# A change to a kernel

A Trainium2 kernel in Tile for eight cores. Each change is traced through the code before it is run; then its result is given, and at the end why.

## The inputs

From the reference program:

~~~python
kernel_name = 'mk_sandwich_d1_jaxref_r8_2ba04a'
~~~

The reference program's inputs, by name, type and shape, before any split over the cores:

~~~text
L0_attn_x: bfloat16 [4, 256, 512]
L0_attn_wq: bfloat16 [512, 512]
L0_attn_wk: bfloat16 [512, 128]
L0_attn_wv: bfloat16 [512, 128]
L0_attn_wo: bfloat16 [512, 512]
L0_ffn_W_base: bfloat16 [512, 512]
L0_ffn_b_base: bfloat16 [512]
L0_ffn_W_gate: bfloat16 [8, 512]
L0_ffn_A: bfloat16 [8, 16, 512]
L0_ffn_B: bfloat16 [8, 512, 16]
~~~

## The kernel

This version passes the check below.

~~~python
import numpy as np
import ml_dtypes
import concourse.bass as bass
from concourse import mybir
from concourse.libnrt import PhysicalAddress, get_dma_mask_from_physical, logical_to_physical_core_id
BF = mybir.dt.bfloat16
F32 = mybir.dt.float32
ALU = mybir.AluOpType
ACT = mybir.ActivationFunctionType
AX = mybir.AxisListType
EPS = 1e-5
NEG = -1e30
P = 128
def input_shard_spec():
    return {"L0_attn_x": (("core_a", "core_b"), None, None)}
def _rope_np():
    freqs = 1.0 / 10000.0 ** (np.arange(0, 16, 2, dtype=np.float32) / 16)
    ang = np.outer(np.arange(256, dtype=np.float32), freqs)
    return np.cos(ang), np.sin(ang)
def _tables():
    cos, sin = _rope_np()
    d = np.arange(P) % 16
    C = cos[:, d // 2].T
    S = sin[:, d // 2].T
    perm = np.zeros((P, 2, 2, P), np.float32)
    for g in range(2):
        for j in range(4):
            for u in range(2):
                for e in range(16):
                    row = 16 * (4 * g + j)
                    col = 32 * j + 16 * u + e
                    perm[row + e, g, 0, col] = 1.0
                    perm[row + (e ^ 1), g, 1, col] = -1.0 if e % 2 == 0 else 1.0
    shared = np.concatenate([C, S, perm.reshape(P, 512)], axis=1)
    sg = np.where(d % 2 == 0, -1.0, 1.0)[:, None]
    per = []
    for h in range(2):
        lo, hi = (0, 192) if h == 0 else (64, 128)
        toks = np.concatenate([np.arange(lo, lo + 64), np.arange(hi, hi + 64)])
        half = (np.arange(P) % 32) // 16
        csq = np.where(half[:, None] == 0, C[:, toks], sg * S[:, toks])
        key = np.arange(P)[:, None]
        mA = (key <= toks[None, :64]).astype(np.float32)
        mB = (key + 128 <= toks[None, 64:]).astype(np.float32)
        mq = np.where(np.arange(256)[None, :] <= toks[:, None], 0.0, NEG)
        per.append(np.concatenate([csq, mA, mB, mq], axis=1))
    bf = ml_dtypes.bfloat16
    return shared.astype(bf), np.concatenate(per, axis=0).astype(bf)
def kernel(tc, ins, outs):
    nc = tc.nc
    x, out = ins["L0_attn_x"], outs[0]
    sh_np, per_np = _tables()
    sh_d = nc.inline_tensor(sh_np, name="tab_shared")
    per_d = nc.inline_tensor(per_np, name="tab_per")
    with tc.sbuf_pool(name="w", bufs=1) as wp, tc.psum_pool(name="pp", bufs=2) as pp, \
            tc.psum_pool(name="po", bufs=1) as op_, tc.psum_pool(name="pm", bufs=2) as pm, \
            tc.manual_schedule():
        def sb(name, shape, dt=F32):
            return wp.tile(shape, dt, name=name)
        def pair():
            return pp.tile([P, 1024], F32, name="pair")
        def bank():
            return pm.tile([P, 512], F32, name="bank")
        def bankb():
            return bank()[:].bitcast(BF)
        nc.scalar.preload_act_table_set("natural_log_exp_and_others")
        xt = sb("xt", [P, 2, 512], BF)
        wq = sb("wq", [P, 4, 512], BF)
        wqs = ins["L0_attn_wq"][:, :].rearrange("(p k) n -> p k n", k=4)
        wk = sb("wk", [P, 4, 128], BF)
        wv = sb("wv", [P, 4, 128], BF)
        tab = sb("tab", [P, 1024], BF)
        ptab = sb("ptab", [P, 256], BF)
        nc.sync.dma_start(out=xt[:, 0, :], in_=x[0, 0:128, :])
        nc.scalar.dma_start(out=xt[:, 1, :], in_=x[0, 128:256, :])
        nc.sync.dma_start(out=wq[:, 0:2, :], in_=wqs[:, 0:2, :])
        nc.scalar.dma_start(out=wq[:, 2:4, :], in_=wqs[:, 2:4, :])
        nc.scalar.dma_start(out=wk[:], in_=ins["L0_attn_wk"][:, :].rearrange("(p k) n -> p k n", k=4))
        nc.scalar.dma_start(out=tab[:], in_=sh_d[:, :])
        hs = nc.sync.partition_id() % 2
        ha = nc.scalar.partition_id() % 2
        nc.sync.dma_start(out=ptab[:], in_=per_d[bass.ds(hs * 128, 128), 0:256])
        nc.sync.dma_start(out=wv[:], in_=ins["L0_attn_wv"][:, :].rearrange("(p k) n -> p k n", k=4))
        Ct, St = tab[:, 0:256], tab[:, 256:512]
        perm = tab[:, 512:1024].rearrange("p (g v c) -> p g v c", g=2, v=2)
        csq, mA, mB = ptab[:, 0:128], ptab[:, 128:192], ptab[:, 192:256]
        wo = sb("wo", [P, 4, 512], BF)
        nc.sync.dma_start(out=wo[:], in_=ins["L0_attn_wo"][:, :].rearrange("(c p) n -> p c n", p=P))
        xw = sb("xw", [P, 512], BF)
        nc.sync.dma_start(out=xw[0:64, :], in_=x[0, bass.ds(hs * 64, 64), :])
        nc.sync.dma_start(out=xw[64:128, :], in_=x[0, bass.ds(192 - hs * 64, 64), :])
        wb = sb("wb", [P, 4, 512], BF)
        nc.sync.dma_start(out=wb[:], in_=ins["L0_ffn_W_base"][:, :].rearrange("(k p) n -> p k n", p=P))
        aa = sb("aa", [P, 512], BF)
        nc.sync.dma_start(out=aa[:], in_=ins["L0_ffn_A"][:, :, :].rearrange("e r d -> (e r) d"))
        wg = sb("wg", [8, 512], BF)
        nc.sync.dma_start(out=wg[:], in_=ins["L0_ffn_W_gate"][:, :])
        bl = sb("bl", [P, 4, 8, 16], BF)
        for k in range(4):
            nc.sync.dma_start(out=bl[:, k, :, :], in_=ins["L0_ffn_B"][:, :, :].rearrange("e (k p) r -> k p e r", p=P)[k])
        bb = sb("bb", [P, 512], BF)
        nc.sync.dma_start(out=bb[:], in_=ins["L0_ffn_b_base"][:].unsqueeze(0).to_broadcast([P, 512]))
        wz = sb("wz", [P, 512], BF)
        nc.vector.memset(wz[:], 0.0)
        epst = sb("epst", [P, 1])
        nc.vector.memset(epst[:], EPS)
        ones = sb("ones", [P, 2], BF)
        nc.vector.memset(ones[:, 0:1], 1.0)
        nc.vector.memset(ones[:, 1:2], -1.0 / 512)
        ev = [sb(f"ev{r}", [P, 512], BF) for r in range(1, 8)]
        for e in ev:
            nc.vector.memset(e[:], 0.0)
        def dummies(n, m=512):
            t = bank()
            for _ in range(n):
                nc.tensor.matmul(t[:, 0:m], lhsT=wz[:, 0:128], rhs=wz[:, 0:m], start=True, stop=True)
        dummies(9)
        ident = sb("ident", [P, P], BF)
        nc.gpsimd.memset(ident[:], 0.0)
        nc.gpsimd.affine_select(out=ident[:], in_=ident[:], compare_op=ALU.not_equal, fill=1.0, base=0, pattern=[[-1, P]], channel_multiplier=1)
        tie = sb("tie", [P, 136], BF)
        nc.gpsimd.iota(tie[:, 128:136], pattern=[[-1, 8]], base=7, channel_multiplier=0, allow_small_or_imprecise_dtypes=True)
        nc.gpsimd.memset(tie[:, 0:128], 0.0)
        nc.gpsimd.tensor_scalar(out=tie[:], in0=tie[:], scalar1=2.0 ** -16, scalar2=0.0, op0=ALU.mult, op1=ALU.add)
        v1 = sb("v1", [P, 2, 8, 17], BF)
        nc.gpsimd.memset(v1[:, :, :, 16:17], 1.0)
        pB = sb("pB", [P, 4, 8, 128], BF)
        nc.gpsimd.memset(pB[:, :, :, 0:64], 0.0)
        with tc.collective(replica_groups=[list(range(8))], shared_outs=[e[:] for e in ev], sems=7) as cc:
            wqr = sb("wqr", [P, 4, 4, 8, 2, 16], BF)
            def qsrc(k):
                return wq[:, k, :].rearrange("p (a r d) -> p r a d", a=8, r=4)
            def swap(k):
                for b in range(2):
                    nc.scalar.copy(out=wqr[:, k, :, :, 1, :].rearrange("p r a (i b) -> p r a i b", b=2)[:, :, :, :, b],
                                   in_=qsrc(k).rearrange("p r a (i b) -> p r a i b", b=2)[:, :, :, :, 1 - b])
            for k in range(3):
                nc.gpsimd.tensor_copy(out=wqr[:, k, :, :, 0, :], in_=qsrc(k))
            mv1 = [sb(f"mv1{t}", [P, 2]) for t in range(2)]
            rs1 = [sb(f"rs1{t}", [P, 1]) for t in range(2)]
            xn = sb("xn", [P, 2, 512], BF)
            xv = xn[:].rearrange("p t (d k) -> p t k d", k=4)
            xnT = sb("xnT", [P, 4, 256], BF)
            xqT = sb("xqT", [P, 4, 128], BF)
            def stats(t):
                st = sb(f"st{t}", [P, 6])
                nc.vector.bn_stats(st[:], xt[:, t, :])
                nc.vector.bn_aggr(mv1[t][:], st[:])
                ln = sb(f"ln1{t}", [P, 1])
                nc.scalar.activation(out=ln[:], in_=mv1[t][:, 1:2], func=ACT.Ln, bias=epst[:], scale=1.0)
                nc.scalar.activation(out=rs1[t][:], in_=ln[:], func=ACT.Exp, scale=-0.5)
            def normx(t):
                nc.vector.tensor_scalar(out=xn[:, t, :], in0=xt[:, t, :], scalar1=mv1[t][:, 0:1], scalar2=rs1[t][:], op0=ALU.subtract, op1=ALU.mult)
            def tr(t):
                psb = bankb()[:, 0:512].rearrange("p (k n) -> p k n", k=4)
                for k in range(4):
                    nc.tensor.transpose(psb[:, k, :], xv[:, t, k, :], ident[:])
                nc.vector.tensor_copy(out=xnT[:, :, 128 * t:128 * (t + 1)], in_=psb)
                off = ha * 64 if t == 0 else 64 - ha * 64
                nc.scalar.copy(out=xqT[:, :, 64 * t:64 * t + 64], in_=psb[:, :, bass.ds(off, 64)])
            stats(0)
            swap(0)
            stats(1)
            normx(0)
            normx(1)
            swap(1)
            tr(0)
            nc.vector.tensor_copy(out=wqr[:, 3, :, :, 0, :], in_=qsrc(3))
            swap(2)
            tr(1)
            swap(3)
            kp = pair()
            for k in range(4):
                nc.tensor.matmul(kp[:, 0:256], lhsT=wk[:, k, :], rhs=xnT[:, k, :], start=(k == 0), stop=(k == 3))
            kC = sb("kC", [P, 256], BF)
            kS = sb("kS", [P, 256], BF)
            nc.vector.tensor_tensor(out=kC[:], in0=kp[:, 0:256], in1=Ct, op=ALU.mult)
            nc.vector.tensor_tensor(out=kS[:], in0=kp[:, 0:256], in1=St, op=ALU.mult)
            q32 = sb("q32", [P, 2, 4, 128], BF)
            k32 = sb("k32", [P, 2, 256], BF)
            qp = pair()
            def qproj(g):
                dst = qp[:, 512 * g:512 * g + 512].rearrange("p (r q) -> p r q", r=4)
                for r in range(4):
                    for k in range(4):
                        nc.tensor.matmul(dst[:, r, :], lhsT=wqr[:, k, r, 4 * g:4 * g + 4].rearrange("p j v d -> p (j v d)"), rhs=xqT[:, k, :], start=(k == 0), stop=(k == 3))
                nc.vector.tensor_tensor(out=q32[:, g, :, :], in0=dst, in1=csq.unsqueeze(1).to_broadcast([P, 4, 128]), op=ALU.mult)
            qproj(0)
            for g in range(2):
                o = kp[:, 512 + 256 * g:768 + 256 * g]
                nc.tensor.matmul(o, lhsT=perm[:, g, 0, :], rhs=kC[:], start=True, stop=False)
                nc.tensor.matmul(o, lhsT=perm[:, g, 1, :], rhs=kS[:], start=False, stop=True)
            nc.scalar.copy(out=k32[:], in_=kp[:, 512:1024].rearrange("p (g n) -> p g n", g=2))
            qproj(1)
            po = op_.tile([P, 1024], F32, name="po")
            pog = po[:].rearrange("p (g n) -> p g n", g=2)
            pA = sb("pA", [P, 4, 8, 128], BF)
            on = sb("on", [P, 2, 2, 128], BF)
            oT = sb("oT", [P, 4, 128], BF)
            rda = sb("rda", [P, 2, 2, 8])
            def sA(j, g, t):
                js = slice(32 * j, 32 * j + 32)
                nc.tensor.matmul(t[:, 512 * g:512 * g + 512], lhsT=k32[js, g, 0:128], rhs=q32[js, g, :, :], start=True, stop=True)
            def sB(i):
                t = pair()
                for g in range(2):
                    for jj in range(2):
                        j = 2 * i + jj
                        js = slice(32 * j, 32 * j + 32)
                        nc.tensor.matmul(t[:, 512 * jj + 256 * g:512 * jj + 256 * g + 256], lhsT=k32[js, g, 128:256], rhs=q32[js, g, :, 64:128], start=True, stop=True)
                return t
            def eA(j, t, gs=(0, 2)):
                n = gs[1] - gs[0]
                nc.scalar.activation(out=pA[:, j, 4 * gs[0]:4 * gs[1], :], in_=t[:, 512 * gs[0]:512 * gs[1]].rearrange("p (r q) -> p r q", q=128), func=ACT.Exp, scale=0.25)
                sl = pA[:, j, 4 * gs[0]:4 * gs[1], 0:64]
                nc.vector.tensor_tensor(out=sl, in0=sl, in1=mA.unsqueeze(1).to_broadcast([P, 4 * n, 64]), op=ALU.mult)
            def eB(i, t):
                dst = pB[:, 2 * i:2 * i + 2, :, 64:128].rearrange("p j h q -> p (j h) q")
                nc.scalar.activation(out=dst, in_=t[:].rearrange("p (h q) -> p h q", q=64), func=ACT.Exp, scale=0.25)
                nc.vector.tensor_tensor(out=dst, in0=dst, in1=mB.unsqueeze(1).to_broadcast([P, 16, 64]), op=ALU.mult)
            def av(j, gs=(0, 1)):
                for g in gs:
                    for r in range(4):
                        o = pog[:, g, 17 * (4 * j + r):17 * (4 * j + r) + 17]
                        nc.tensor.matmul(o, lhsT=pA[:, j, 4 * g + r, :], rhs=v1[:, 0, 4 * g + j, :], start=True, stop=False, skip_group_check=True)
                        nc.tensor.matmul(o, lhsT=pB[:, j, 4 * g + r, :], rhs=v1[:, 1, 4 * g + j, :], start=False, stop=True, skip_group_check=True)
            def flip(i):
                psb = bankb()[:, 0:256].rearrange("p (g q) -> p g q", g=2)
                for g in range(2):
                    nc.tensor.transpose(psb[:, g, :], on[:, g, i, :], ident[:])
                nc.vector.tensor_copy(out=oT[:].rearrange("p (g i) q -> p g i q", g=2)[:, :, i, :], in_=psb)
            def norm(i):
                src = pog[:, :, 136 * i:136 * i + 136].rearrange("p g (h e) -> p g h e", e=17)
                nc.vector.reciprocal(rda[:, i, :, :].unsqueeze(3), src[:, :, :, 16:17])
                nc.vector.tensor_tensor(out=on[:, :, i, :].rearrange("p g (h e) -> p g h e", e=16), in0=src[:, :, :, 0:16], in1=rda[:, i, :, :].unsqueeze(3).to_broadcast([P, 2, 8, 16]), op=ALU.mult)
                flip(i)
            wbc = sb("wbc", [P, 5, 512], BF)
            agT = sb("agT", [P, 4, 136], BF)
            wmu = sb("wmu", [P, 5])
            def wmean():
                t = bank()
                for dc in range(4):
                    for oc in range(4):
                        nc.tensor.matmul(t[:, dc:dc + 1], lhsT=wb[:, oc, 128 * dc:128 * dc + 128], rhs=ones[:, 1:2], start=(oc == 0), stop=(oc == 3))
                for k in range(4):
                    nc.tensor.matmul(t[:, 4:5], lhsT=bl[:, k, :, :].rearrange("p e r -> p (e r)"), rhs=ones[:, 1:2], start=(k == 0), stop=(k == 3))
                nc.vector.tensor_copy(out=wmu[:], in_=t[:, 0:5])
            def wT(dc):
                psb = bankb()[:, 0:512]
                for oc in range(4):
                    src = wb[:, oc, 128 * dc:128 * dc + 128] if dc < 4 else bl[:, oc, :, :].rearrange("p e r -> p (e r)")
                    nc.tensor.transpose(psb[:, 128 * oc:128 * oc + 128], src, ident[:])
                return psb
            def wTe(dc, psb, act=False):
                if act:
                    nc.scalar.activation(out=wbc[:, dc, :], in_=psb, func=ACT.Identity, bias=wmu[:, dc:dc + 1], scale=1.0)
                else:
                    nc.vector.tensor_scalar(out=wbc[:, dc, :], in0=psb, scalar1=wmu[:, dc:dc + 1], scalar2=None, op0=ALU.add)
            def agx():
                psb = bankb()[:, 0:544].rearrange("p (k n) -> p k n", k=4)
                for dc in range(4):
                    nc.tensor.transpose(psb[:, dc, 0:128], aa[:, 128 * dc:128 * dc + 128], ident[:])
                    nc.tensor.transpose(psb[:, dc, 128:136], wg[:, 128 * dc:128 * dc + 128], ident[0:8, 0:8])
                nc.vector.tensor_copy(out=agT[:], in_=psb)
            woc = sb("woc", [P, 4, 512], BF)
            wom = sb("wom", [P, 4])
            def pool_mean(dst, src, n, name):
                cur, w = src, 256
                while w >= 1:
                    nxt = sb(f"{name}{w}", [P, n, w])
                    nc.gpsimd.tensor_tensor(out=nxt[:], in0=cur[:, :, 0:w], in1=cur[:, :, w:2 * w], op=ALU.add)
                    cur, w = nxt, w // 2
                nc.gpsimd.tensor_scalar(out=dst, in0=cur[:, :, 0], scalar1=-1.0 / 512, scalar2=0.0, op0=ALU.mult, op1=ALU.add)
            pool_mean(wom[:], wo, 4, "wos")
            for c in range(4):
                nc.gpsimd.tensor_scalar(out=woc[:, c, :], in0=wo[:, c, :], scalar1=wom[:, c:c + 1], scalar2=1.0, op0=ALU.add, op1=ALU.mult)
            bsum = sb("bsum", [P, 1])
            pool_mean(bsum[:], bb[:].unsqueeze(1), 1, "bbs")
            bc = sb("bc", [P, 512], BF)
            nc.gpsimd.tensor_scalar(out=bc[:], in0=bb[:], scalar1=bsum[:], scalar2=1.0, op0=ALU.add, op1=ALU.mult)
            mvo = sb("mvo", [P, 2])
            xc = sb("xc", [P, 512])
            def own():
                sto = sb("sto", [P, 6])
                nc.vector.bn_stats(sto[:], xw[:])
                nc.vector.bn_aggr(mvo[:], sto[:])
                nc.vector.tensor_scalar(out=xc[:], in0=xw[:], scalar1=mvo[:, 0:1], scalar2=None, op0=ALU.subtract)
            t0, t1 = pair(), pair()
            sA(0, 0, t0)
            sA(0, 1, t0)
            sA(1, 0, t1)
            sA(1, 1, t1)
            vp = bank()
            for c in range(2):
                for k in range(4):
                    nc.tensor.matmul(vp[:, 128 * c:128 * c + 128], lhsT=xnT[:, k, 128 * c:128 * c + 128], rhs=wv[:, k, :], start=(k == 0), stop=(k == 3))
            eA(0, t0)
            nc.scalar.copy(out=v1[:, :, :, 0:16], in_=vp[:, 0:256].rearrange("p (c g d) -> p c g d", c=2, d=16))
            eA(1, t1)
            b0 = sB(0)
            agx()
            eB(0, b0)
            t2 = pair()
            sA(2, 0, t2)
            sA(2, 1, t2)
            own()
            eA(2, t2)
            b1 = sB(1)
            av(0)
            av(1)
            norm(0)
            eB(1, b1)
            t3 = pair()
            sA(3, 0, t3)
            sA(3, 1, t3)
            wmean()
            w0 = wT(0)
            wTe(0, w0)
            eA(3, t3, (0, 1))
            av(2)
            av(3, (0,))
            eA(3, t3, (1, 2))
            dummies(2)
            av(3, (1,))
            norm(1)
            flag = sb("flag", [1, 1], mybir.dt.int32)
            def safe_flag():
                a = sb("fl_a", [P, 32])
                src = rda[:].rearrange("p i g h -> p (i g h)")
                nc.gpsimd.tensor_scalar(out=a[:], in0=src, scalar1=2.0 ** -60, scalar2=None, op0=ALU.is_ge)
                b = sb("fl_b", [P, 32])
                nc.gpsimd.tensor_scalar(out=b[:], in0=src, scalar1=2.0 ** 60, scalar2=None, op0=ALU.is_le)
                c = sb("fl_c", [P, 32], BF)
                nc.gpsimd.tensor_tensor(out=c[:], in0=a[:], in1=b[:], op=ALU.mult)
                return c
            def sq_rstd(src, name, scale=1.0, bias=0.0):
                junk = sb(name + "_junk", [P, 512], BF)
                ss = sb(name + "_ss", [P, 1])
                nc.scalar.activation(out=junk[:], in_=src, func=ACT.Square, scale=scale, accum_out=ss[:])
                ln = sb(name + "_l", [P, 1])
                nc.scalar.activation(out=ln[:], in_=ss[:], func=ACT.Ln, bias=epst[:], scale=1.0 / 512)
                rs = sb(name + "_r", [P, 1])
                nc.scalar.activation(out=rs[:], in_=ln[:], func=ACT.Exp, scale=-0.5, bias=bias)
                return ln, rs
            mine = sb("mine", [P, 512], BF)
            def tail(tag, prep):
                big = pair()
                ps, pr = big[:, 0:512], big[:, 512:1024]
                for i, c in enumerate((0, 2, 1, 3)):
                    nc.tensor.matmul(ps, lhsT=oT[:, c, :], rhs=woc[:, c, :], start=(i == 0), stop=(i == 3))
                if prep:
                    w = [wT(1)]
                    wTe(1, w[0])
                    w.append(wT(2))
                    wTe(2, w[1])
                _, r1 = sq_rstd(ps, tag + "n1")
                u = sb(tag + "u", [P, 512], BF)
                nc.vector.scalar_tensor_tensor(out=u[:], in0=ps, scalar=r1[:], in1=xc[:], op0=ALU.mult, op1=ALU.add)
                ph = pair()
                nc.tensor.matmul(ph[:, 0:136], lhsT=ident[:], rhs=tie[:], start=True, stop=False)
                if prep:
                    w.append(wT(3))
                    wTe(3, w[2], act=True)
                ln2, r2 = sq_rstd(u[:], tag + "n2")
                s2 = sb(tag + "s2", [P, 1])
                nc.scalar.activation(out=s2[:], in_=ln2[:], func=ACT.Exp, scale=0.5)
                uT = sb(tag + "uT", [P, 4, 128], BF)
                psb = bankb()[:, 0:512]
                for k in range(4):
                    nc.tensor.transpose(psb[:, 128 * k:128 * k + 128], u[:, 128 * k:128 * k + 128], ident[:])
                nc.vector.tensor_copy(out=uT[:], in_=psb.rearrange("p (k n) -> p k n", k=4))
                x1 = sb(tag + "x1", [P, 512])
                nc.gpsimd.tensor_scalar(out=x1[:], in0=u[:], scalar1=mvo[:, 0:1], scalar2=1.0, op0=ALU.add, op1=ALU.mult)
                b2 = sb(tag + "b2", [P, 1])
                nc.gpsimd.tensor_scalar(out=b2[:], in0=ln2[:], scalar1=-0.5, scalar2=0.0, op0=ALU.mult, op1=ALU.add)
                ds = sb(tag + "ds", [P, 128], BF)
                nc.gpsimd.tensor_scalar(out=ds[:], in0=ident[:], scalar1=s2[:], scalar2=0.0, op0=ALU.mult, op1=ALU.add)
                for k in range(4):
                    nc.tensor.matmul(ph[:, 0:136], lhsT=uT[:, k, :], rhs=agT[:, k, :], start=False, stop=(k == 3))
                if prep:
                    w.append(wT(4))
                lg = ph[:, 128:136]
                m8 = sb(tag + "m8", [P, 8])
                nc.vector.max(m8[:], lg)
                nb = sb(tag + "nb", [P, 1])
                nc.vector.tensor_scalar(out=nb[:], in0=m8[:, 0:1], scalar1=r2[:], scalar2=-1.0, op0=ALU.mult, op1=ALU.mult)
                e8 = sb(tag + "e8", [P, 8])
                nc.scalar.activation(out=e8[:], in_=lg, func=ACT.Exp, scale=r2[:], bias=nb[:])
                if prep:
                    wTe(4, w[3], act=True)
                em = sb(tag + "em", [P, 8])
                es = sb(tag + "es", [P, 1])
                nc.vector.scalar_tensor_tensor(out=em[:], in0=lg, scalar=m8[:, 1:2], in1=e8[:], op0=ALU.is_ge, op1=ALU.mult, accum_out=es[:])
                nc.vector.reciprocal(es[:], es[:])
                hw = sb(tag + "hw", [P, 8, 16], BF)
                nc.vector.scalar_tensor_tensor(out=hw[:], in0=ph[:, 0:128].rearrange("p (e r) -> p e r", e=8), scalar=es[:], in1=em[:].unsqueeze(2).to_broadcast([P, 8, 16]), op0=ALU.mult, op1=ALU.mult)
                for k in range(4):
                    nc.tensor.matmul(pr, lhsT=uT[:, k, :], rhs=wbc[:, k, :], start=(k == 0), stop=False)
                nc.tensor.matmul(pr, lhsT=ds[:], rhs=bc[:], start=False, stop=False)
                psb = bankb()
                nc.tensor.transpose(psb[:, 0:128], hw[:].rearrange("p e r -> p (e r)"), ident[:])
                hT = sb(tag + "hT", [P, 128], BF)
                nc.vector.tensor_copy(out=hT[:], in_=psb[:, 0:128])
                nc.tensor.matmul(pr, lhsT=hT[:], rhs=wbc[:, 4, :], start=False, stop=True)
                if prep:
                    fc = safe_flag()
                    pf = bank()
                    nc.tensor.matmul(pf[0:1, 0:32], lhsT=ones[:, 0:1], rhs=fc[:], start=True, stop=True)
                    with nc.allow_low_precision(reason="counts up to 4096"):
                        nc.vector.tensor_reduce(out=flag[:], in_=pf[0:1, 0:32], op=ALU.add, axis=AX.X)
                _, r3 = sq_rstd(pr, tag + "n3", scale=r2[:], bias=b2[:])
                nc.vector.scalar_tensor_tensor(out=mine[:], in0=pr, scalar=r3[:], in1=x1[:], op0=ALU.mult, op1=ALU.add)
            tail("", True)
            good = nc.values_load(flag[0:1, 0:1], min_val=0, max_val=32 * P)
            with tc.If(good < 32 * P):
                mq = sb("mq", [P, 256], BF)
                nc.sync.dma_start(out=mq[:], in_=per_d[bass.ds(hs * 128, 128), 256:512])
                for i in range(2):
                    for g in range(2):
                        for h8 in range(8):
                            j, r = 2 * i + h8 // 4, h8 % 4
                            js = slice(32 * j, 32 * j + 32)
                            t = bank()
                            nc.tensor.matmul(t[:, 0:256], lhsT=q32[js, g, r, :], rhs=k32[js, g, :], start=True, stop=True)
                            sm = sb("f_sm", [P, 256])
                            nc.vector.tensor_tensor(out=sm[:], in0=t[:, 0:256], in1=mq[:], op=ALU.add)
                            mx = sb("f_mx", [P, 1])
                            nc.vector.tensor_reduce(out=mx[:], in_=sm[:], op=ALU.max, axis=AX.X)
                            nc.vector.tensor_scalar(out=mx[:], in0=mx[:], scalar1=-0.25, scalar2=None, op0=ALU.mult)
                            pq = sb("f_pq", [P, 256], BF)
                            den = sb("f_den", [P, 1])
                            nc.scalar.activation(out=pq[:], in_=sm[:], func=ACT.Exp, scale=0.25, bias=mx[:], accum_out=den[:])
                            psb = bankb()[:, 0:256]
                            for c in range(2):
                                nc.tensor.transpose(psb[:, 128 * c:128 * c + 128], pq[:, 128 * c:128 * c + 128], ident[:])
                            pT = sb("f_pT", [P, 256], BF)
                            nc.vector.tensor_copy(out=pT[:], in_=psb)
                            o = pog[:, g, 16 * h8:16 * h8 + 16]
                            for c in range(2):
                                nc.tensor.matmul(o, lhsT=pT[:, 128 * c:128 * c + 128], rhs=v1[:, c, 4 * g + j, 0:16], start=(c == 0), stop=(c == 1))
                            nc.vector.reciprocal(den[:], den[:])
                            nc.vector.tensor_scalar(out=on[:, g, i, 16 * h8:16 * h8 + 16], in0=o, scalar1=den[:], scalar2=None, op0=ALU.mult)
                    flip(i)
                tail("f_", False)
            ob = out[:, :, :].rearrange("b (c p) f -> b c p f", p=64)
            nc.sync.dma_start(out=ob[0, 0], in_=mine[0:64, :])
            nc.scalar.dma_start(out=ob[0, 3], in_=mine[64:128, :])
            for arm in tc.SwitchCoreId([mybir.EngineType.Pool], n=256):
                rank = arm.logical % 8
                phys = [logical_to_physical_core_id(arm.logical - rank + r, arm.node_id_4, trn_type="TRN2") for r in range(8)]
                masks = [get_dma_mask_from_physical(q, phys[0]) for q in phys]
                if rank:
                    pa = PhysicalAddress.from_phys(phys[0])
                    cc.remote_dma(ev[rank - 1][:], mine[:], remote_sem=cc.sems[rank - 1], pid=pa.pnc, routing_id=pa.rid, dma_engine_mask=masks[rank])
                else:
                    cc.wait_entry_barrier(synchronizes=[e[:] for e in ev])
                    for r in range(1, 8):
                        cc.wait_inc(cc.sems[r - 1], bin(masks[r]).count("1"), acquire=[ev[r - 1][:]])
        for n, r in enumerate((1, 2, 3, 4, 6, 5, 7)):
            eng = nc.sync if n % 2 == 0 else nc.scalar
            e = ev[r - 1]
            if r % 2:
                eng.dma_start(out=out[r // 2, 64:192, :], in_=e[:])
            else:
                eng.dma_start(out=ob[r // 2, 0], in_=e[0:64, :])
                eng.dma_start(out=ob[r // 2, 3], in_=e[64:128, :])
~~~

## The check

Each version is built for the chip and then run in the instruction-level simulator with its race detector on. The run must end, and the outputs must be finite and agree with the reference within bounds. A version can fail by a data race, a semaphore race, a deadlock, NaN or inf, wrong values, a read of memory that it has not written, or a refusal by the build. The simulator fills memory that was never written with NaN and refuses most reads of bytes that still belong to an earlier tile. Tile gives a tile its slot at its first write; tiles of one tag take their slots in the order in which the code first writes them, while other ready work may be reordered; a deadlock over slots is found when the kernel is built.

## Change 1, to the kernel above

~~~diff
--- before.py
+++ after.py
@@ -76,16 +76,15 @@
         nc.sync.dma_start(out=wq[:, 0:2, :], in_=wqs[:, 0:2, :])
         nc.scalar.dma_start(out=wq[:, 2:4, :], in_=wqs[:, 2:4, :])
         nc.scalar.dma_start(out=wk[:], in_=ins["L0_attn_wk"][:, :].rearrange("(p k) n -> p k n", k=4))
-        nc.scalar.dma_start(out=tab[:], in_=sh_d[:, :])
         hs = nc.sync.partition_id() % 2
         ha = nc.scalar.partition_id() % 2
         nc.sync.dma_start(out=ptab[:], in_=per_d[bass.ds(hs * 128, 128), 0:256])
-        nc.sync.dma_start(out=wv[:], in_=ins["L0_attn_wv"][:, :].rearrange("(p k) n -> p k n", k=4))
-        Ct, St = tab[:, 0:256], tab[:, 256:512]
+        nc.sync.dma_start(out=tab[:], in_=sh_d[:, :])
         perm = tab[:, 512:1024].rearrange("p (g v c) -> p g v c", g=2, v=2)
         csq, mA, mB = ptab[:, 0:128], ptab[:, 128:192], ptab[:, 192:256]
         wo = sb("wo", [P, 4, 512], BF)
         nc.sync.dma_start(out=wo[:], in_=ins["L0_attn_wo"][:, :].rearrange("(c p) n -> p c n", p=P))
+        nc.sync.dma_start(out=wv[:], in_=ins["L0_attn_wv"][:, :].rearrange("(p k) n -> p k n", k=4))
         xw = sb("xw", [P, 512], BF)
         nc.sync.dma_start(out=xw[0:64, :], in_=x[0, bass.ds(hs * 64, 64), :])
         nc.sync.dma_start(out=xw[64:128, :], in_=x[0, bass.ds(192 - hs * 64, 64), :])
@@ -130,12 +129,15 @@
             wqr = sb("wqr", [P, 4, 4, 8, 2, 16], BF)
             def qsrc(k):
                 return wq[:, k, :].rearrange("p (a r d) -> p r a d", a=8, r=4)
-            def swap(k):
-                for b in range(2):
-                    nc.scalar.copy(out=wqr[:, k, :, :, 1, :].rearrange("p r a (i b) -> p r a i b", b=2)[:, :, :, :, b],
-                                   in_=qsrc(k).rearrange("p r a (i b) -> p r a i b", b=2)[:, :, :, :, 1 - b])
-            for k in range(3):
-                nc.gpsimd.tensor_copy(out=wqr[:, k, :, :, 0, :], in_=qsrc(k))
+            def plain(eng, k):
+                eng.tensor_copy(out=wqr[:, k, :, :, 0, :], in_=qsrc(k))
+            def swap(cp, k, b):
+                cp(out=wqr[:, k, :, :, 1, :].rearrange("p r a (i b) -> p r a i b", b=2)[:, :, :, :, b],
+                   in_=qsrc(k).rearrange("p r a (i b) -> p r a i b", b=2)[:, :, :, :, 1 - b])
+            plain(nc.gpsimd, 0)
+            plain(nc.gpsimd, 1)
+            sc = nc.scalar.copy
+            vc = nc.vector.tensor_copy
             mv1 = [sb(f"mv1{t}", [P, 2]) for t in range(2)]
             rs1 = [sb(f"rs1{t}", [P, 1]) for t in range(2)]
             xn = sb("xn", [P, 2, 512], BF)
@@ -159,23 +161,27 @@
                 off = ha * 64 if t == 0 else 64 - ha * 64
                 nc.scalar.copy(out=xqT[:, :, 64 * t:64 * t + 64], in_=psb[:, :, bass.ds(off, 64)])
             stats(0)
-            swap(0)
+            swap(sc, 0, 0)
             stats(1)
             normx(0)
+            plain(nc.vector, 2)
             normx(1)
-            swap(1)
+            swap(sc, 0, 1)
+            swap(sc, 1, 0)
             tr(0)
-            nc.vector.tensor_copy(out=wqr[:, 3, :, :, 0, :], in_=qsrc(3))
-            swap(2)
+            plain(nc.vector, 3)
+            swap(sc, 1, 1)
             tr(1)
-            swap(3)
+            dummies(2)
+            swap(vc, 3, 0)
+            swap(vc, 3, 1)
+            swap(sc, 2, 0)
+            swap(sc, 2, 1)
             kp = pair()
             for k in range(4):
                 nc.tensor.matmul(kp[:, 0:256], lhsT=wk[:, k, :], rhs=xnT[:, k, :], start=(k == 0), stop=(k == 3))
-            kC = sb("kC", [P, 256], BF)
-            kS = sb("kS", [P, 256], BF)
-            nc.vector.tensor_tensor(out=kC[:], in0=kp[:, 0:256], in1=Ct, op=ALU.mult)
-            nc.vector.tensor_tensor(out=kS[:], in0=kp[:, 0:256], in1=St, op=ALU.mult)
+            kCS = sb("kCS", [P, 2, 256], BF)
+            nc.vector.tensor_tensor(out=kCS[:], in0=kp[:, 0:256].unsqueeze(1).to_broadcast([P, 2, 256]), in1=tab[:, 0:512].rearrange("p (v n) -> p v n", v=2), op=ALU.mult)
             q32 = sb("q32", [P, 2, 4, 128], BF)
             k32 = sb("k32", [P, 2, 256], BF)
             qp = pair()
@@ -188,9 +194,13 @@
             qproj(0)
             for g in range(2):
                 o = kp[:, 512 + 256 * g:768 + 256 * g]
-                nc.tensor.matmul(o, lhsT=perm[:, g, 0, :], rhs=kC[:], start=True, stop=False)
-                nc.tensor.matmul(o, lhsT=perm[:, g, 1, :], rhs=kS[:], start=False, stop=True)
+                nc.tensor.matmul(o, lhsT=perm[:, g, 0, :], rhs=kCS[:, 0, :], start=True, stop=False)
+                nc.tensor.matmul(o, lhsT=perm[:, g, 1, :], rhs=kCS[:, 1, :], start=False, stop=True)
             nc.scalar.copy(out=k32[:], in_=kp[:, 512:1024].rearrange("p (g n) -> p g n", g=2))
+            wom = sb("wom", [P, 4])
+            for c in (0, 2):
+                wj = sb(f"wj{c}", [P, 512], BF)
+                nc.vector.tensor_scalar(out=wj[:], in0=wo[:, c, :], scalar1=-1.0 / 512, scalar2=0.0, op0=ALU.mult, op1=ALU.add, accum_out=wom[:, c:c + 1])
             qproj(1)
             po = op_.tile([P, 1024], F32, name="po")
             pog = po[:].rearrange("p (g n) -> p g n", g=2)
@@ -198,22 +208,25 @@
             on = sb("on", [P, 2, 2, 128], BF)
             oT = sb("oT", [P, 4, 128], BF)
             rda = sb("rda", [P, 2, 2, 8])
-            def sA(j, g, t):
-                js = slice(32 * j, 32 * j + 32)
-                nc.tensor.matmul(t[:, 512 * g:512 * g + 512], lhsT=k32[js, g, 0:128], rhs=q32[js, g, :, :], start=True, stop=True)
+            def sA(i, g):
+                t = pair()
+                for jj in range(2):
+                    js = slice(64 * i + 32 * jj, 64 * i + 32 * jj + 32)
+                    nc.tensor.matmul(t[:, 512 * jj:512 * jj + 512], lhsT=k32[js, g, 0:128], rhs=q32[js, g, :, :], start=True, stop=True)
+                return t
             def sB(i):
                 t = pair()
                 for g in range(2):
                     for jj in range(2):
-                        j = 2 * i + jj
-                        js = slice(32 * j, 32 * j + 32)
+                        js = slice(64 * i + 32 * jj, 64 * i + 32 * jj + 32)
                         nc.tensor.matmul(t[:, 512 * jj + 256 * g:512 * jj + 256 * g + 256], lhsT=k32[js, g, 128:256], rhs=q32[js, g, :, 64:128], start=True, stop=True)
                 return t
-            def eA(j, t, gs=(0, 2)):
-                n = gs[1] - gs[0]
-                nc.scalar.activation(out=pA[:, j, 4 * gs[0]:4 * gs[1], :], in_=t[:, 512 * gs[0]:512 * gs[1]].rearrange("p (r q) -> p r q", q=128), func=ACT.Exp, scale=0.25)
-                sl = pA[:, j, 4 * gs[0]:4 * gs[1], 0:64]
-                nc.vector.tensor_tensor(out=sl, in0=sl, in1=mA.unsqueeze(1).to_broadcast([P, 4 * n, 64]), op=ALU.mult)
+            def eA(i, g, t, jjs=(0, 2)):
+                n = jjs[1] - jjs[0]
+                dst = pA[:, 2 * i + jjs[0]:2 * i + jjs[1], 4 * g:4 * g + 4, :]
+                nc.scalar.activation(out=dst, in_=t[:, 512 * jjs[0]:512 * jjs[1]].rearrange("p (j r q) -> p j r q", q=128, r=4), func=ACT.Exp, scale=0.25)
+                sl = dst[:, :, :, 0:64]
+                nc.vector.tensor_tensor(out=sl, in0=sl, in1=mA.unsqueeze(1).unsqueeze(1).to_broadcast([P, n, 4, 64]), op=ALU.mult)
             def eB(i, t):
                 dst = pB[:, 2 * i:2 * i + 2, :, 64:128].rearrange("p j h q -> p (j h) q")
                 nc.scalar.activation(out=dst, in_=t[:].rearrange("p (h q) -> p h q", q=64), func=ACT.Exp, scale=0.25)
@@ -224,16 +237,19 @@
                         o = pog[:, g, 17 * (4 * j + r):17 * (4 * j + r) + 17]
                         nc.tensor.matmul(o, lhsT=pA[:, j, 4 * g + r, :], rhs=v1[:, 0, 4 * g + j, :], start=True, stop=False, skip_group_check=True)
                         nc.tensor.matmul(o, lhsT=pB[:, j, 4 * g + r, :], rhs=v1[:, 1, 4 * g + j, :], start=False, stop=True, skip_group_check=True)
-            def flip(i):
+            def flip(i, gs=(0, 1)):
                 psb = bankb()[:, 0:256].rearrange("p (g q) -> p g q", g=2)
-                for g in range(2):
+                for g in gs:
                     nc.tensor.transpose(psb[:, g, :], on[:, g, i, :], ident[:])
-                nc.vector.tensor_copy(out=oT[:].rearrange("p (g i) q -> p g i q", g=2)[:, :, i, :], in_=psb)
-            def norm(i):
-                src = pog[:, :, 136 * i:136 * i + 136].rearrange("p g (h e) -> p g h e", e=17)
-                nc.vector.reciprocal(rda[:, i, :, :].unsqueeze(3), src[:, :, :, 16:17])
-                nc.vector.tensor_tensor(out=on[:, :, i, :].rearrange("p g (h e) -> p g h e", e=16), in0=src[:, :, :, 0:16], in1=rda[:, i, :, :].unsqueeze(3).to_broadcast([P, 2, 8, 16]), op=ALU.mult)
-                flip(i)
+                sl = slice(gs[0], gs[-1] + 1)
+                nc.vector.tensor_copy(out=oT[:].rearrange("p (g i) q -> p g i q", g=2)[:, sl, i, :], in_=psb[:, sl, :])
+            def norm(i, gs=(0, 1)):
+                sl, n = slice(gs[0], gs[-1] + 1), len(gs)
+                src = pog[:, sl, 136 * i:136 * i + 136].rearrange("p g (h e) -> p g h e", e=17)
+                rd = rda[:, i, sl, :].unsqueeze(3)
+                nc.vector.reciprocal(rd, src[:, :, :, 16:17])
+                nc.vector.tensor_tensor(out=on[:, sl, i, :].rearrange("p g (h e) -> p g h e", e=16), in0=src[:, :, :, 0:16], in1=rd.to_broadcast([P, n, 8, 16]), op=ALU.mult)
+                flip(i, gs)
             wbc = sb("wbc", [P, 5, 512], BF)
             agT = sb("agT", [P, 4, 136], BF)
             wmu = sb("wmu", [P, 5])
@@ -263,21 +279,20 @@
                     nc.tensor.transpose(psb[:, dc, 128:136], wg[:, 128 * dc:128 * dc + 128], ident[0:8, 0:8])
                 nc.vector.tensor_copy(out=agT[:], in_=psb)
             woc = sb("woc", [P, 4, 512], BF)
-            wom = sb("wom", [P, 4])
-            def pool_mean(dst, src, n, name):
-                cur, w = src, 256
-                while w >= 1:
-                    nxt = sb(f"{name}{w}", [P, n, w])
-                    nc.gpsimd.tensor_tensor(out=nxt[:], in0=cur[:, :, 0:w], in1=cur[:, :, w:2 * w], op=ALU.add)
-                    cur, w = nxt, w // 2
-                nc.gpsimd.tensor_scalar(out=dst, in0=cur[:, :, 0], scalar1=-1.0 / 512, scalar2=0.0, op0=ALU.mult, op1=ALU.add)
-            pool_mean(wom[:], wo, 4, "wos")
-            for c in range(4):
+            cur, w = wo[:].rearrange("p (a b) n -> p a b n", b=2)[:, :, 1, :], 256
+            while w >= 1:
+                nxt = sb(f"wos{w}", [P, 2, w])
+                nc.gpsimd.tensor_tensor(out=nxt[:], in0=cur[:, :, 0:w], in1=cur[:, :, w:2 * w], op=ALU.add)
+                cur, w = nxt, w // 2
+            nc.gpsimd.tensor_scalar(out=wom[:].rearrange("p (a b) -> p a b", b=2)[:, :, 1], in0=cur[:, :, 0], scalar1=-1.0 / 512, scalar2=0.0, op0=ALU.mult, op1=ALU.add)
+            for c in (0, 2, 1, 3):
                 nc.gpsimd.tensor_scalar(out=woc[:, c, :], in0=wo[:, c, :], scalar1=wom[:, c:c + 1], scalar2=1.0, op0=ALU.add, op1=ALU.mult)
             bsum = sb("bsum", [P, 1])
-            pool_mean(bsum[:], bb[:].unsqueeze(1), 1, "bbs")
             bc = sb("bc", [P, 512], BF)
-            nc.gpsimd.tensor_scalar(out=bc[:], in0=bb[:], scalar1=bsum[:], scalar2=1.0, op0=ALU.add, op1=ALU.mult)
+            def bias():
+                bj = sb("bj", [P, 512], BF)
+                nc.vector.tensor_scalar(out=bj[:], in0=bb[:], scalar1=-1.0 / 512, scalar2=0.0, op0=ALU.mult, op1=ALU.add, accum_out=bsum[:])
+                nc.gpsimd.tensor_scalar(out=bc[:], in0=bb[:], scalar1=bsum[:], scalar2=1.0, op0=ALU.add, op1=ALU.mult)
             mvo = sb("mvo", [P, 2])
             xc = sb("xc", [P, 512])
             def own():
@@ -285,44 +300,46 @@
                 nc.vector.bn_stats(sto[:], xw[:])
                 nc.vector.bn_aggr(mvo[:], sto[:])
                 nc.vector.tensor_scalar(out=xc[:], in0=xw[:], scalar1=mvo[:, 0:1], scalar2=None, op0=ALU.subtract)
-            t0, t1 = pair(), pair()
-            sA(0, 0, t0)
-            sA(0, 1, t0)
-            sA(1, 0, t1)
-            sA(1, 1, t1)
+            def warm(n):
+                for _ in range(n):
+                    nc.tensor.matmul(po[:, 272:512], lhsT=wz[:, 0:128], rhs=wz[:, 0:240], start=True, stop=True, skip_group_check=True)
+            a00 = sA(0, 0)
             vp = bank()
             for c in range(2):
                 for k in range(4):
                     nc.tensor.matmul(vp[:, 128 * c:128 * c + 128], lhsT=xnT[:, k, 128 * c:128 * c + 128], rhs=wv[:, k, :], start=(k == 0), stop=(k == 3))
-            eA(0, t0)
-            nc.scalar.copy(out=v1[:, :, :, 0:16], in_=vp[:, 0:256].rearrange("p (c g d) -> p c g d", c=2, d=16))
-            eA(1, t1)
+            nc.vector.tensor_copy(out=v1[:, :, :, 0:16], in_=vp[:, 0:256].rearrange("p (c g d) -> p c g d", c=2, d=16))
+            a01 = sA(0, 1)
+            eA(0, 0, a00)
             b0 = sB(0)
             agx()
+            own()
+            eA(0, 1, a01)
+            warm(4)
+            a10 = sA(1, 0)
             eB(0, b0)
-            t2 = pair()
-            sA(2, 0, t2)
-            sA(2, 1, t2)
-            own()
-            eA(2, t2)
+            wmean()
+            w0 = wT(0)
             b1 = sB(1)
+            warm(4)
             av(0)
             av(1)
+            eA(1, 0, a10)
             norm(0)
+            a11 = sA(1, 1)
             eB(1, b1)
-            t3 = pair()
-            sA(3, 0, t3)
-            sA(3, 1, t3)
-            wmean()
-            w0 = wT(0)
             wTe(0, w0)
-            eA(3, t3, (0, 1))
-            av(2)
+            warm(4)
+            av(2, (0,))
             av(3, (0,))
-            eA(3, t3, (1, 2))
-            dummies(2)
+            bias()
+            eA(1, 1, a11, (0, 1))
+            av(2, (1,))
+            eA(1, 1, a11, (1, 2))
+            norm(1, (0,))
+            warm(2)
             av(3, (1,))
-            norm(1)
+            norm(1, (1,))
             flag = sb("flag", [1, 1], mybir.dt.int32)
             def safe_flag():
                 a = sb("fl_a", [P, 32])
@@ -443,8 +460,12 @@
                     flip(i)
                 tail("f_", False)
             ob = out[:, :, :].rearrange("b (c p) f -> b c p f", p=64)
-            nc.sync.dma_start(out=ob[0, 0], in_=mine[0:64, :])
-            nc.scalar.dma_start(out=ob[0, 3], in_=mine[64:128, :])
+            def store(eng, r, src):
+                if r % 2:
+                    eng.dma_start(out=out[r // 2, 64:192, :], in_=src[:])
+                else:
+                    eng.dma_start(out=ob[r // 2, 0:4:3], in_=src[:].rearrange("(c p) f -> c p f", c=2))
+            store(nc.sync, 0, mine)
             for arm in tc.SwitchCoreId([mybir.EngineType.Pool], n=256):
                 rank = arm.logical % 8
                 phys = [logical_to_physical_core_id(arm.logical - rank + r, arm.node_id_4, trn_type="TRN2") for r in range(8)]
@@ -456,11 +477,5 @@
                     cc.wait_entry_barrier(synchronizes=[e[:] for e in ev])
                     for r in range(1, 8):
                         cc.wait_inc(cc.sems[r - 1], bin(masks[r]).count("1"), acquire=[ev[r - 1][:]])
-        for n, r in enumerate((1, 2, 3, 4, 6, 5, 7)):
-            eng = nc.sync if n % 2 == 0 else nc.scalar
-            e = ev[r - 1]
-            if r % 2:
-                eng.dma_start(out=out[r // 2, 64:192, :], in_=e[:])
-            else:
-                eng.dma_start(out=ob[r // 2, 0], in_=e[0:64, :])
-                eng.dma_start(out=ob[r // 2, 3], in_=e[64:128, :])
+        for n, r in enumerate((1, 2, 4, 3, 6, 5, 7)):
+            store(nc.scalar if n % 2 == 0 else nc.sync, r, ev[r - 1])
~~~

### Trace

1. Hunks in order.
   - `tab` moves to the sync queue and `wv` goes later. `Ct, St` are dropped.
   - `plain` and `swap(cp, k, b)` split the fill of `wqr` over Pool, ACT and DVE. `dummies(2)` adds a `bank`.
   - `kCS` replaces `kC` and `kS`.
   - Columns 0 and 2 of `wom` come from DVE `accum_out`, columns 1 and 3 from a Pool tree.
   - `sA(i, g)` and `eA(i, g, t, jjs)` regroup the scores. `flip` and `norm` take `gs`.
   - `bias()` fills `bsum` by `accum_out`.
   - `warm(n)` writes `po[:, 272:512]`. The attention order changes.
   - `store` merges two output DMAs into one for even ranks.

2. Loads and names. `tab` is still written whole by one DMA before `kCS` and `perm` use it. `wv` is written before the `vp` matmuls. `Ct` and `St` had readers only in the two removed products. `wom` is now created before the `wj` loop. Nothing dangles.

3. Is every part of `wqr` written before `qproj(0)`? The plain halves are k=0,1 on Pool and k=2,3 on DVE. The swaps are (0,0), (0,1), (1,0), (1,1), (2,0), (2,1) on ACT and (3,0), (3,1) on DVE. That makes all four plain and all eight swapped pieces. Each swap operand is [P,4,8,8], three free dims in SBUF, and `tensor_copy` takes the same `out` and `in_` keywords elsewhere. Coverage is complete.

4. `kCS`: in0 is `kp[:, 0:256]` broadcast to [P,2,256], in1 is `tab[:, 0:512]` as [P,2,256]. Only one input is in PSUM, as the Trainium skill's PSUM page requires. v=0 selects C and v=1 selects S, which matches `perm[:, g, 0]` with `kCS[:, 0]` and `perm[:, g, 1]` with `kCS[:, 1]`.

5. `wom`. For c=0 and 2, wj = wo·(-1/512)+0 and its fp32 sum is -mean. Whether `op1=ALU.add` acts per element with 0.0 or as the reduction, the result is the same sum. The Pool view `[:, :, 1, :]` of "(a b)" takes c=1 and 3. The tree runs w=256, 128, ..., 1, and the final write goes to columns 1 and 3. Thus all four columns have a writer before `woc` in order 0,2,1,3. `bsum` follows the same form, and `bias()` runs before `tail`. Whether the accumulator starts afresh is not printed for this form; `scalar_tensor_tensor` with `accum_out=es[:]` uses an unset target too, but that is another instruction, so a small uncertainty remains.

6. Scores. `sA(0,0)` writes j=0 to columns 0:512 from partitions 0:32, and j=1 to 512:1024 from partitions 32:64. Each row tile has its own bank. `sA(1,1)` uses partitions 64:96 and 96:128 likewise. In `sB`, bank jj receives only row tile jj, at 256·g. No bank sees two row tiles within a tile's life, so the row-tile collision of the PSUM page does not arise. `eA` maps (j r q) to `pA[:, 2i+jj, 4g+r, q]`, the indices `av` reads. The mask operands have three free dims [n,4,64].

7. Pair slots, two of them: kp, qp, a00, a01, b0, a10, b1, a11, big, ph.
   - a00 needs kp freed by the `k32` copy, and a01 needs qp freed by the second `q32` product.
   - b0 follows `eA(0,0,a00)`, a10 follows `eA(0,1,a01)`, b1 follows `eB(0,b0)`, and a11 follows `eA(1,0,a10)`.
   - big follows `eB(1,b1)` and ph follows the last `eA`.
   Every release is written in the code before the next claimant, so no cycle forms.

8. Bank slots before `tail`: nine dummies, tr0, tr1, dummies(2), vp, agx, wmean, w0, flip(0), flip(1,g0), flip(1,g1). The long holder is w0, read by `wTe(0, w0)` after `norm(0)`. flip(0) can take wmean's slot, freed by the `wmu` copy. flip(1,g0) comes after `wTe`. No wait runs backwards.

9. `av` inputs.
   - av(0) and av(1) follow both `eA(0, *)` and `eB(0)`.
   - av(2,(0,)) and av(3,(0,)) need `pA[:, 2:4, 0:4]` from a10 and pB from `eB(1)`; both precede.
   - av(2,(1,)) follows jjs=(0,1), and av(3,(1,)) follows jjs=(1,2).
   - `norm(1,(0,))` covers h8 0..7 of g=0, that is j=2 and j=3, both written. `norm(1,(1,))` comes last. `rda` is full before `safe_flag`.

10. Does `warm` damage po? Bank 0 holds g=0 in columns 0:272 (17·16=272), and `warm` takes the other 240. Its `start=True` clears the bank's bits but not its data, and it never falls inside an `av` start/stop pair on the in-order PE. No partial sum is open, so no sum is lost. `norm(0)` reads bank 0 on DVE while later `warm` calls write it; Tile orders same-bank accesses of two engines within one tensor. `warm(2)` after `norm(1,(0,))` is covered by the same ordering. The warm columns are never read.

11. Partial `flip`. For gs=(1,), sl=1:2, only `psb[:, 1, :]` is transposed and only it is copied, into oT chunk 3. The unwritten half is not read. For gs=(0,) it is chunk 1.

12. Output DMA. `ob[r // 2, 0:4:3]` selects chunks 0 and 3, shape [2,64,512]. The source is `src[:].rearrange("(c p) f -> c p f", c=2)`. Is this the warned pattern, a non-leading dim that steps whole partitions? Here p is the second dim and steps one partition; the DMA page says that the DGE takes the partition from dim 0 only. Taken literally, the read would leave the tile's row. Against this, c steps exactly 64 rows and p exactly one row with count 64, so the two fold into one dim of 128 rows, unlike the page's `p k f` example. Whether the builder folds them is not visible. This stays open. The logical mapping is right: partitions 0:64 go to chunk 0 and 64:128 to chunk 3, as before.

13. Final stores still cover ranks 1 to 7 once each, over both queues, to disjoint rows. The `wait_inc` lines with `acquire` are unchanged, and `mine` is only read by its store and the remote DMA.

14. Weighing. Slots, banks and indices close. The riskiest new access is the split-partition source in `store`. Its two partition dims are contiguous, which favours one 128-partition access, so `.rearrange("(c p) f -> c p f", c=2)` probably names the intended bytes. If it does not, the first sign would be a read outside the tile. The forecast is a pass, with that store and the new `accum_out` form as the remaining doubt.

Verdict before the run: it passes the check (chance of passing: 68 in 100).

### Result

The version read memory that it had not written, or went out of bounds.

~~~text
concourse.bass_interp.WorkerFailure: Worker process crashed during simulation: 1 (exit code 1), 2 (exit code 1), 3 (exit code 1), 4 (exit code 1), 5 (exit code 1), 6 (exit code 1), 7 (exit code 1), 8 (exit code 1)
Worker 1 raised ValueError: mine_519: access pattern [[32768, 2], [1, 32768]] at element offset 0, with 2-byte elements, spans bytes [0, 65536) of each partition, counted from the tensor's first byte there, but the tensor's bytes there are [0, 1024). On trn2 a run past the end does not wrap into the next partition: it lands on whatever is allocated after the tensor in the same one. Keep the access inside the tensor, or allocate one tensor that covers the whole range
(The other workers' errors are in this exception's `raised`, and on stderr.)
~~~

## Trying a fix

Step 12 left this fault open. In `mine_519`, `c` became dim 0, [32768, 2] (64 rows of 512), while `p` and `f` folded into [1, 32768]: 65536 bytes against a 1024-byte row. Splitting the even-rank store into two partition slices repairs ranks 0, 2, 4 and 6.

~~~diff
--- before.py
+++ after.py
@@ -465,5 +465,6 @@
                     eng.dma_start(out=out[r // 2, 64:192, :], in_=src[:])
                 else:
-                    eng.dma_start(out=ob[r // 2, 0:4:3], in_=src[:].rearrange("(c p) f -> c p f", c=2))
+                    eng.dma_start(out=ob[r // 2, 0], in_=src[0:64, :])
+                    eng.dma_start(out=ob[r // 2, 3], in_=src[64:128, :])
             store(nc.sync, 0, mine)
             for arm in tc.SwitchCoreId([mybir.EngineType.Pool], n=256):
~~~

Each source now has its partitions in dim 0 and 1024 bytes per partition, inside the tile, and the destinations are those of the passing kernel. Four more DMAs bring no new tile or slot. The error came at the final stores, perhaps before all other work was compared, so wrong values from `accum_out` or a race around `warm` could still show. Slots, banks and indices close on recount, so a pass is likely. Chance of passing: 85 in 100.

The patched version passed the check.

The pass confirms that the partition-slice stores stay inside their tiles, and that the `accum_out` sums and `warm` writes, doubted in the forecast, pass this check; the patched version was not run on a chip. This cures the fault and adds no ordering. It gives up only the merging of two output DMAs into one for ranks 0, 2, 4 and 6. The shared `store` leaves no other place to mend.

## Why change 1 failed

Only dim 0 of an SBUF access pattern names partitions; every later dim steps inside one partition's row. The Trainium skill's DMA page states this rule. Before the change each half was its own slice, `mine[0:64, :]` or `e[64:128, :]`, so dim 0 walked the partitions and the rest stayed within a row.

A chip would be harmed: the DMA page records, as measured on trn2, that an SBUF source run past its row reads whatever is allocated after it in that partition.

The trace in hindsight. Step 12 reached the right line and quoted the rule, then set it aside. It leaned on c and p to "fold into one dim of 128 rows". Their steps in the source would allow that, but nothing printed shows that the builder does it.

Calling the case "unlike the page's `p k f` example" was also wrong. In "c p f", p is a non-leading dim stepping a whole partition, exactly what that page warns of; `c=2` and [P, 512] were printed. Step 14 carried the error on, though it did guess the form of the first sign.

Its other doubt, the `accum_out` form of step 5, is not borne out: the patched version keeps those lines and passes. Step 8 stands: it saw that w0 is held past `norm(0)` and gave flip(0) the slot that wmean had freed, so two slots suffice.

To carry over. When a DMA reads or writes an SBUF tile through a rearranged view, write out the view's step and count pairs: only dim 0 may step partitions, and the later dims must stay inside one row of the tile.
